# A change to a kernel

A Trainium2 kernel in raw Bass. Each change is traced through the code before it is run; then its result is given, and at the end why.

## The inputs

From the reference program:

~~~python
kernel_name = 'mk_flamingo_gated_d4_seqx_r8_8a6472'
~~~

The reference program's inputs, by name, type and shape:

~~~text
x: float32 [4, 512, 128]
ctx_1024: float32 [4, 77, 128]
mask_BxSxS2_bk0: bool [4, 512, 77]
mask_Bx1x1xS2_bf1: bool [4, 1, 1, 77]
g_xattn: float32 [4]
g_ffn: float32 [4]
L0_xattn_Wq: float32 [128, 128]
L0_xattn_bq: float32 [128]
L0_xattn_Wk: float32 [128, 128]
L0_xattn_bk: float32 [128]
L0_xattn_Wv: float32 [128, 128]
L0_xattn_bv: float32 [128]
L0_xattn_Wo: float32 [128, 128]
L0_xattn_bo: float32 [128]
L0_ffn_router_w: float32 [128, 8]
L0_ffn_router_b: float32 [8]
L0_ffn_expert_w: float32 [8, 128, 128]
L0_ffn_expert_b: float32 [8, 128]
L1_xattn_Wq: float32 [128, 128]
L1_xattn_Wk: float32 [128, 128]
L1_xattn_Wv: float32 [128, 128]
L1_xattn_gq: float32 [128]
L1_xattn_bq: float32 [128]
L1_xattn_gk: float32 [128]
L1_xattn_bk: float32 [128]
L1_xattn_gv: float32 [128]
L1_xattn_bv: float32 [128]
L1_ffn_gate_w: float32 [8, 128]
L1_ffn_wg: float32 [8, 512, 128]
L1_ffn_bg: float32 [8, 512]
L1_ffn_wi: float32 [8, 512, 128]
L1_ffn_bi: float32 [8, 512]
L1_ffn_wo: float32 [8, 128, 512]
L1_ffn_bo: float32 [8, 128]
L2_xattn_Wq: float32 [128, 1024]
L2_xattn_bq: float32 [1024]
L2_xattn_Wk: float32 [128, 1024]
L2_xattn_bk: float32 [1024]
L2_xattn_Wv: float32 [128, 1024]
L2_xattn_bv: float32 [1024]
L2_xattn_Wo: float32 [1024, 128]
L2_xattn_bo: float32 [128]
L2_ffn_g1: float32 [128]
L2_ffn_Wq: float32 [128, 128]
L2_ffn_Wdkv: float32 [128, 64]
L2_ffn_Wuk: float32 [64, 128]
L2_ffn_Wuv: float32 [64, 128]
L2_ffn_Wo: float32 [128, 128]
L2_ffn_g2: float32 [128]
L2_ffn_gate_w: float32 [128, 8]
L2_ffn_w1: float32 [8, 128, 256]
L2_ffn_w2: float32 [8, 256, 128]
L3_xattn_w_q: float32 [128, 128]
L3_xattn_b_q: float32 [128]
L3_xattn_w_k: float32 [128, 128]
L3_xattn_b_k: float32 [128]
L3_xattn_w_v: float32 [128, 128]
L3_xattn_b_v: float32 [128]
L3_xattn_w_o: float32 [128, 128]
L3_xattn_b_o: float32 [128]
L3_ffn_Wp1: float32 [128, 128]
L3_ffn_bp1: float32 [128]
L3_ffn_Wp2: float32 [128, 8]
L3_ffn_bp2: float32 [8]
L3_ffn_W1: float32 [8, 128, 256]
L3_ffn_b1: float32 [8, 256]
L3_ffn_W2: float32 [8, 256, 128]
L3_ffn_b2: float32 [8, 128]
L3_ffn_Wo: float32 [128, 128]
L3_ffn_bo: float32 [128]
~~~

## The kernel

This version passes the check below. Parts that the changes do not touch are left out, as marked.

~~~python
import numpy as np
import concourse.bass as bass
from concourse import mybir
from contextlib import ExitStack
F32 = mybir.dt.float32
BF16 = mybir.dt.bfloat16
F16 = mybir.dt.float16
I32 = mybir.dt.int32
U8 = mybir.dt.uint8
ALU = mybir.AluOpType
ACT = mybir.ActivationFunctionType
AX = mybir.AxisListType
B, S, D = 4, 512, 128
KEYS = 77
H, HD = 16, 8
HD2 = 64
P = 128
TB = S // P
NT = B * TB
HK = H * KEYS
CK = B * KEYS
NC = -(-HK // P)
# ... lines 23 to 35 left out
LN_EPS, RMS_EPS = 1e-5, 1e-6
X0, F0, X1, F1, X2, MLA, MOE, X3, F3 = range(9)
KV1 = 2
ROUNDS = {X0: 1, F0: 1, X1: 2, F1: 1, X2: 1, MLA: 2, MOE: 1, X3: 1, F3: 1}
TURNED = {X0: 1, F0: 1, X1: 2, F1: 1, X2: 1, MLA: 1, MOE: 1, X3: 1, F3: 1}
def before(table, s, kv):
    return sum(B * table[i] for i in range(s)) + (kv if s > X1 else 0)
ROUND0 = {s: before(ROUNDS, s, KV1) + (KV1 if s == X1 else 0) for s in range(9)}
TURN0 = {s: before(TURNED, s, KV1) + (KV1 if s == X1 else 0) for s in range(9)}
X_NEW = {X0: NT, F0: B + NT, X1: NT, F1: B + NT * E, X2: NT, MLA: B, MOE: NT * E, X3: B + NT, F3: B}
XNEW0 = {s: 2 + sum(X_NEW[i] for i in range(s)) for s in range(10)}
LAYER = {X0: 0, X1: 1, X2: 2, X3: 3}
# ... lines 48 to 54 stand in the diff
class Tile:
    def __init__(self, g, u, k):
        self.k = k
        self.n = k if g is None else g * u + k
        self.group = k // TB if g is None else (g + k // TB if u == TB else None)
    def slot(self, m):
        return self.k % m
def skewed_loop(eng, steps, total, unroll):
# ... lines 63 to 84 left out
GROUPS = {
    "a": [("ident", P), ("hm", H), ("desc", E), ("gates", 8), ("ctxT", CK),
# ... lines 87 to 104 left out
def build(nc, x_in, packed, w_ffn1, w_moe, w_ffn3, rope, mask1, mask3, out):
    ctx = ExitStack()
    with ctx:
        def sb(name, shape, dt=F32):
            return ctx.enter_context(nc.sbuf_tensor(name, shape, dt))
        def sem(name):
            return ctx.enter_context(nc.semaphore(name))
        W = sb("W", [P, PACKED])
        def w(name, rows=P):
            a, n = PLACE[name]
            return W[0:rows, a:a + n]
        x = sb("x", [P, NT, D])
        FT = sb("FT", [P, B * S])
        xn_s = sb("xn_s", [P, TB, D])
        xnT_s = sb("xnT_s", [P, S])
        q1_s = sb("q1_s", [P, S])
        oT_s = (q1_s, xnT_s)
        qs = sb("qs", [P, 2, P])
        KBD = sb("KBD", [P, B, HK])
        VW = sb("VW", [P, B, NC, D])
        VBD = sb("VBD", [P, HK])
        att = sb("att", [P, 4, HK])
        PT = sb("PT", [P, 2, NC, P])
        C = sb("C", [P, B * HK])
        U = sb("U", [P, 3 * E * HID1])
        mask_u8 = sb("mask_u8", [P, NT * KEYS], U8)
        mask3_u8 = sb("mask3_u8", [P, CK], U8)
        bo3 = sb("bo3", [P, D])
        identb = sb("identb", [P, P], BF16)
        cmaskb = sb("cmaskb", [P, HK], BF16)
        diagb = sb("diagb", [P, P], BF16)
        tg = sb("tg", [P, 8])
        stats = sb("stats", [P, NT, 6])
        mv = sb("mv", [P, NT, 2])
# ... lines 139 to 144 stand in the diff
        ri = sb("ri", [P, 2, H])
        negm = sb("negm", [P, 2, TB])
        rec = sb("rec", [P, TB])
        o_sum = sb("o_sum", [P, TB, VE])
        w_all = sb("w_all", [P, NT, E])
        w_c = sb("w_c", [P, TB, E])
        G3 = sb("G3", [P, 6, B, E])
        hp_s = sb("hp_s", [P, B])
        chosen = sb("chosen", [P, B], I32)
        r_s = PT[:, 0, 0:TB, :]
        att_flat = att[:, :, :].rearrange("p a n -> p (a n)")
        wT_s = att_flat[0:E, 2 * HK:2 * HK + B * S].rearrange("e (i p) -> e i p", p=P)
        wT_c = PT[0:E, 0, 0:TB, :]
        G = att[:, :, :].rearrange("p a n -> p (a n)")[:, 0:12 * NT * E].rearrange("p (k t e) -> p k t e", k=12, e=E)
        xn_at = (xn_s, PT[:, 1, 4:8, :])
        VBD_at = (VBD[:, :], att[:, 3, :])
        mask3_f = att[:, 1, 0:CK]
        kT_s = att[:, 0, 0:CK]
        vT_s = PT[:, 0, 0:4, :].rearrange("p c n -> p (c n)")[:, 0:CK]
# ... lines 164 to 168 left out
        y = U[:, 9100:9100 + NT * D].rearrange("p (t d) -> p t d", d=D)
        cosT = U[:, 11264:11264 + S]
        sinT = U[:, 11264 + S:11264 + 2 * S]
        WG1 = U[:, 0:E * HID1].rearrange("p (e n) -> p e n", e=E)
        WI1 = U[:, E * HID1:2 * E * HID1].rearrange("p (e n) -> p e n", e=E)
        WO1 = U[:, 2 * E * HID1:3 * E * HID1].rearrange("p (e j d) -> p e j d", e=E, d=D)
        bgi = sb("bgi", [P, 2, E, J1])
        W1M = U[:, 0:E * HID2].rearrange("p (e n) -> p e n", e=E)
        W2M = U[:, E * HID2:2 * E * HID2].rearrange("p (e j d) -> p e j d", e=E, d=D)
        W3F = U[:, 4096:4096 + E * SEL].rearrange("p (e n) -> p e n", e=E)
        mneg = C[:, 0:NT * KEYS].rearrange("p (t k) -> p t k", k=KEYS)
# ... lines 180 to 186 stand in the diff
        nb3 = C[:, 0:B * HK // 2].bitcast(BF16).rearrange("p (b n) -> p b n", b=B)
        qh = VBD[:, 0:2 * S].rearrange("p (a n) -> p a n", a=2)
        Pm = att[:, :, :].rearrange("p a n -> p (a n)")[:, 0:2 * TB * S].rearrange("p (a i n) -> p a i n", a=2, i=TB)
        o_s = C[:, B * S:2 * B * S].rearrange("p (t d) -> p t d", d=D)
        c_s = C[:, B * S:2 * B * S]
        R0 = 12 * NT * E
        sg = att_flat[:, R0:R0 + 2 * S].rearrange("p (a n) -> p a n", a=2)
        hh = att_flat[:, R0 + 2 * S:R0 + 4 * S].rearrange("p (a n) -> p a n", a=2)
        sel = att[:, 0:2, 0:SEL]
        hh3 = att_flat[:, 2 * HK:2 * HK + 2 * J2 * S].rearrange("p (a f n) -> p a f n", a=2, f=J2)
        wide = PT[:, :, 0:E, :]
        hsum = PT[:, :, E, :]
        ps = ctx.enter_context(nc.psum_tensor("ps", [P, 8, BANK], F32))
# ... lines 200 to 204 left out
        s_stats, s_aggr, s_ve, s_rstd, s_xn = map(sem, ("stats_done", "aggregated", "var_eps", "rstd_done", "normed"))
# ... lines 206 to 212 left out
        y_set, nb_set, mneg_set, scratch = sem("y_set"), sem("nb_set"), sem("mneg_set"), sem("scratch")
# ... lines 214 to 219 left out
        m_scores, m_rowmax, m_expd, m_probsT_ps, m_probsT, m_attn, m_rec, m_normed = map(
            sem, ("m_scores", "m_rowmax", "m_expd", "m_probsT_ps", "m_probsT", "m_attn", "m_rec", "m_normed"))
# ... lines 222 to 224 left out
        v_chain, v_split = sem("v_chain"), sem("v_split")
# ... lines 226 to 235 left out
        def tiles_before(s):
            return LAYER[s] * NT
# ... lines 238 to 243 left out
        def turn_bank(s, b):
            return 5 if s in (X0, F0, F1, MOE) and b % 2 == 1 else 7
        def tok(b, i, n=1):
            return bass.ds(b * TB + i, n)
        def cols(b, n=S):
# ... lines 249 to 268 left out
        def _(sp):
            for sm, n in CREDITS:
                sp.sem_inc(sm, n)
            def load(dst, src, g):
                sp.dma_start(dst, src).then_inc(ld[g], 16)
# ... lines 274 to 287 left out
            load(U[:, 11264:11264 + 2 * S], rope, "rope")
            sp.wait_ge(x_new, XNEW0[MLA])
            load(U[:, 4096:4096 + E * SEL], w_ffn3, "f3")
            for b in range(B):
                sp.wait_ge(x_new, XNEW0[F3] + b + 1)
                sp.dma_start(out[b * S:(b + 1) * S, :].rearrange("(t p) d -> p t d", p=P),
# ... lines 294 to 296 left out
        def _(pe):
            mm = pe.matmul
            ident = w("ident")
# ... lines 300 to 304 left out
            def turn(nth, rounds, rows=P, s=None, b=0):
                pe.wait_ge(s_xn, TB * rounds)
                two = s is not None and turn_bank(s, 1) != 7
                pe.wait_ge(turned_sb, nth if two else nth + 1)
                bank = 7 if s is None else turn_bank(s, b)
                for i in range(TB):
                    t = pe.transpose(ps[:, bank, i * rows:(i + 1) * rows], xn_at[nth % 2][0:rows, i, :],
                                     ident[0:rows, 0:rows])
                t.then_inc(turned, 1)
            def prepare(s, after):
                starts(pe, s)
                first = B if s == MLA else 0
                ahead = 1 if turn_bank(s, 1) != 7 else 0
                if s in WARM:
                    pe.wait_ge(turned_sb, TURN0[s] + 1)
                    keep_warm(WARM[s])
                for b in range(B + ahead):
                    if b < B:
                        if b == 0 and ahead:
                            pe.wait_ge(turned_sb, TURN0[s] + 1)
                        turn(TURN0[s] + b, ROUND0[s] + first + b + 1, s=s, b=b)
                    if after is not None and b >= ahead:
                        after(b - ahead)
            def turned_copied(s, b):
                pe.wait_ge(turned_sb, TURN0[s] + b + 2)
# ... lines 330 to 335 left out
            def weighted_bias(n, rows):
                pe.wait_ge(w_ready, n + 1)
                for b in range(B):
                    for i in range(TB):
                        t = pe.transpose(ps[0:E, 2 + b, i * P:(i + 1) * P], w_all[:, b * TB + i, :], ident)
                    t.then_inc(wT_ps, 1)
                for b in range(B):
                    pe.wait_ge(wT_sb, n * B + b + 1)
                    for i in range(TB):
                        t = mm(ps[:, 2 + b, i * D:(i + 1) * D], wT_s[:, b * TB + i, :], rows, start=True, stop=True)
                    t.then_inc(wb_ps, 1)
            def fold_values(s, wo, b):
                n = FOLD[s] * B + b
                pe.wait_ge(vbd, n + 1)
                pe.wait_ge(vw_sb, n + 1)
                for c in range(NC):
                    m = P if c < NC - 1 else LAST
                    t = mm(ps[0:m, fold_bank(s, b) + c // 4, (c % 4) * D:(c % 4 + 1) * D], VBD_at[b % 2][:, c * P:c * P + m], wo,
                           start=True, stop=True)
                t.then_inc(vw_ps, 1)
            def keys_values(s):
                starts(pe, s)
                if s in (X0, X3):
# ... lines 359 to 364 left out
                        mm(ps[:, 2, 0:CK], w("rot"), kT_s, start=True, stop=True).then_inc(kv_ps, 1)
                        pe.wait_ge(kv_chain, 3)
                    fold_values(s, w(f"{l}wo"), 0)
                elif s == X1:
                    for b in range(B):
                        t = mm(ps[0:KEYS, b // 2, (b % 2) * 2 * D:(b % 2 + 1) * 2 * D],
                               w("ctxT")[:, b * KEYS:(b + 1) * KEYS], w("1wkv"), start=True, stop=True)
# ... lines 372 to 378 stand in the diff
                        if u >= 6:
                            pe.wait_ge(kv_sb, KV_SB0[X2] + u - 5)
                        wt = w("2wk") if u % 2 == 0 else w("2wv")
                        c = u // 2
                        mm(ps[:, u % 6, 0:CK], wt[:, c * D:(c + 1) * D], w("ctxT"), start=True, stop=True)\
                            .then_inc(kv_ps, 1)
                    keep_warm(WARM_FOLD)
                    pe.wait_ge(kv_sb, KV_SB0[X2] + H)
                    for u in range(3 * H):
# ... lines 388 to 391 left out
                        rows = slice(r, r + HD2)
                        lhs = (w("2wqT")[rows, c * D:(c + 1) * D],
                               w("2b")[rows, c:c + 1].to_broadcast([HD2, P]),
                               w("2wo")[rows, c * D:(c + 1) * D])[k]
                        rhs = (kT2, kT2, vT2)[k][rows, c, :]
# ... lines 397 to 399 left out
                    for b in range(B):
                        if b >= 2:
                            pe.wait_ge(fold_act, 3 * H // 2 + b - 1)
                        for c in range(NC):
                            m = P if c < NC - 1 else LAST
                            k = 3 * (b % 2) + c // 4
                            t = pe.transpose(ps[0:m, k, (c % 4) * D:(c % 4 + 1) * D], VWT[:, b, c * P:c * P + m],
                                             ident)
                        t.then_inc(fold_ps, 1)
            def cross(s):
                n0 = tiles_before(s)
                def score(t):
                    pe.wait_ge(staged, t.n + n0 + 1)
                    if s in (X1, X2):
                        pe.wait_ge(scores_read, t.n + (LAYER[s] - 1) * NT + 1)
                    else:
                        pe.wait_ge(shifted, t.n + n0 + 1)
# ... lines 417 to 426 left out
                def turn_probs(t):
                    pe.wait_ge(probs, t.n + n0 + 3)
                    if isinstance(t.n, int) and t.n == 0 and s in (X0, X3):
                        pe.wait_ge(vw_sb, (FOLD[s] + 1) * B + 1)
                    for k in range(3):
                        pe.wait_ge(probsT, t.n * 3 + 3 * n0 + k + 1)
                        for c in range(4 * k, min(4 * k + 4, NC)):
                            m = P if c < NC - 1 else LAST
                            q = pe.transpose(ps[0:m, 3 + k, (c % 4) * P:(c % 4 + 1) * P],
                                             att[:, 2 + t.slot(2), c * P:c * P + m], ident)
# ... lines 437 to 439 left out
                def late_fold(t):
                    if s in (X0, X3) and isinstance(t.n, int) and t.n + 2 < B:
                        fold_values(s, w(f"{LAYER[s]}wo"), t.n + 2)
                def product(t):
                    pe.wait_ge(x_new, t.n + XNEW0[s] + (B if s == X3 else 0) - 1)
                    for k in range(3):
                        pe.wait_ge(probsT, t.n * 3 + 3 * n0 + k + 4)
                        for c in range(4 * k, min(4 * k + 4, NC)):
                            m = P if c < NC - 1 else LAST
                            q = mm(ps[:, 6 + t.slot(2), 0:D], PT[0:m, t.slot(2), c, :],
# ... lines 450 to 463 left out
                skewed_loop(pe, [(score, 0), (late_fold, 0), (product, 3), (turn_probs, 2)], NT, TB)
            def experts(s, J, wg, wi, wo):
                units = E * J
                u0 = UNIT0[s]
                bias = 1 if s == F1 else 0
# ... lines 469 to 471 left out
                def chunk(c):
                    def up(u):
                        e, j = divmod(u, J)
                        if s == F1:
# ... lines 476 to 479 left out
                        if wi is not None:
# ... lines 481 to 483 left out
                    def down(u):
                        e, j = divmod(u, J)
                        if s == F1:
# ... lines 487 to 496 left out
                    for u in range(1, units):
                        up(u)
                        if s == F1 and u == 1:
                            pe.wait_ge(scratch_w, c + 1)
                            for i in range(TB):
                                t = pe.transpose(ps[0:E, 6, i * P:(i + 1) * P], w_c[:, i, :], ident)
                            t.then_inc(wT_ps, 1)
                        down(u - 1)
                        if s == F1 and u == 2:
# ... lines 506 to 517 left out
            fold_values(X0, w("0wo"), 1)
# ... lines 519 to 526 left out
                    m = mm(ps[:, 6 * t.slot(2) + c, :], qs[:, t.slot(2), :], w("0we")[:, c * BANK:(c + 1) * BANK],
                           start=True, stop=True)
                m.then_inc(e0_ps, 1)
            skewed_loop(pe, [(experts0, 0)], NT, TB)
            keys_values(X1)
            def q1(b):
                turned_copied(X1, b)
                for i in range(TB):
# ... lines 535 to 541 stand in the diff
            cross(X1)
            prepare(F1, lambda b: route(F1, b, w("1gw")))
            pe.wait_ge(ld["f1"], 16)
            experts(F1, J1, WG1, WI1, WO1)
            keys_values(X2)
            prepare(X2, None)
            cross(X2)
            pe.wait_ge(ld["d"], 16)
            def latents(b):
                turned_copied(MLA, b)
                mm(ps[:, 6, :], w("mwq"), xnT_s[:, :], start=True, stop=True).then_inc(mla_ps, 1)
                mm(ps[0:LAT, 5, :], w("mwd"), xnT_s[:, :], start=True, stop=True).then_inc(mla_ps, 1)
            prepare(MLA, latents)
            for b in range(B):
                pe.wait_ge(mla_sb, b * 2 + 2)
                for i in range(TB):
                    t = mm(ps[:, b, i * D:(i + 1) * D], c_s[0:LAT, b * S + i * P:b * S + (i + 1) * P], w("mwuv", LAT),
                           start=True, stop=True)
                t.then_inc(v_ps, 1)
                pe.wait_ge(mla_sb, 2 * B)
                if b >= 2:
                    pe.wait_ge(mla_sb, 2 * B + b - 1)
                mm(ps[:, 4 + 2 * (b % 2), :], w("mwuk", LAT), c_s[0:LAT, b * S:(b + 1) * S], start=True, stop=True)\
                    .then_inc(mla_ps, 1)
            pe.wait_ge(mla_sb, 3 * B)
            pe.wait_ge(v_split, B)
            pe.wait_ge(ones_set, 2)
            pe.wait_ge(bf_done, 3)
            def score(t):
                n = t.n
                b, _ = batch_and_head(t)
                pe.wait_ge(head_q, n + 1)
                for i in range(TB):
                    pe.wait_ge(m_expd, n * 4 + i + 1)
                    z = (i + 1) * P
                    mm(ps[:, i, i * P:z], identb[:, :], diagb[:, :], start=True, stop=False, skip_group_check=True)
                    mm(ps[:, i, 0:z], qh[:, t.slot(2), i * P:(i + 1) * P], KT[:, bass.ds(b * S, z)], start=False, stop=True,
                       skip_group_check=True).then_inc(m_scores, 1)
            def turn_probs(t):
                n = t.n
                for k in range(3):
                    pe.wait_ge(m_probsT, n * 3 + k + 1)
                    for c in range(4 * k, min(4 * k + 4, len(BLOCKS))):
# ... lines 585 to 587 left out
                        q = pe.transpose(ps[:, 4 + k, (c % 4) * P:(c % 4 + 1) * P],
                                         Pm[:, t.slot(2), i, j * P:(j + 1) * P], ident)
# ... lines 590 to 603 left out
            for b in range(B):
                for i in range(TB):
                    t = pe.transpose(ps[:, b, i * P:(i + 1) * P], o_s[:, b * TB + i, :], ident)
# ... lines 607 to 613 left out
            prepare(MOE, lambda b: route(MOE, b, w("mgw")))
            pe.wait_ge(ld["moe"], 16)
            experts(MOE, J2, W1M, None, W2M)
            keys_values(X3)
            def q3(b):
# ... lines 619 to 623 left out
                mm(ps[:, 3 + b % 3, :], w("rot"), FT[:, b * S:(b + 1) * S], start=True, stop=True).then_inc(rot_ps, 1)
            prepare(X3, q3)
            fold_values(X3, w("3wo"), 1)
            cross(X3)
            prepare(F3, None)
            pe.wait_ge(turned_sb, TURN0[F3] + B + 1)
            mm(ps[:, 6, 0:B], w("wp1"), FT[:, S - 1:B * S:S], start=True, stop=True).then_inc(pol, 1)
# ... lines 631 to 641 left out
            def down3(t):
# ... lines 643 to 649 left out
                pe.wait_ge(x_new, t.n + XNEW0[F3])
# ... lines 651 to 655 left out
        def _(act):
# ... lines 657 to 659 left out
            def turned_copy(s, b, k, copies):
                act.wait_ge(turned, TURN0[s] + k * B + b + 2)
                for dst, scale, bias in copies:
                    if bias is not None:
                        t = go(dst, ps[:, turn_bank(s, b), :], ACT.Identity, scale=scale, bias=bias)
                    elif scale is not None:
                        t = go(dst, ps[:, turn_bank(s, b), :], ACT.Copy, scale=scale)
                    else:
                        t = go(dst, ps[:, turn_bank(s, b), :], ACT.Copy)
# ... lines 669 to 675 left out
            def fold_values(s, b):
                n = b + FOLD[s] * B
                act.wait_ge(vw_ps, n + 3)
                copy_vw(b, fold_bank(s, b)).then_inc(vw_sb, 1)
            def keys_values(s):
                starts(act, s)
                if s in (X0, X3):
# ... lines 683 to 685 left out
                    go(kT_s, ps[:, 0, 0:CK], ACT.Identity, bias=b_[:, 1:2]).then_inc(kv_sb, 1)
                    act.wait_ge(kv_ps, KV_PS0[s] + 2)
                    go(vT_s, ps[:, 1, 0:CK], ACT.Identity, bias=b_[:, 2:3]).then_inc(kv_sb, 1)
                    fold_values(s, 0)
                elif s == X1:
                    act.wait_ge(ld["b"], 16)
                    gb = w("1gb")
                    for r, dst in enumerate((kT_s, vT_s)):
# ... lines 694 to 700 stand in the diff
                        c = u // 2
                        act.wait_ge(kv_ps, KV_PS0[X2] + u + 1)
                        k = 8 if u % 2 == 0 else 16
                        go((kT2 if u % 2 == 0 else vT2)[:, c, :], ps[:, u % 6, 0:CK], ACT.Identity,
                           bias=w("2b")[:, k + c:k + c + 1]).then_inc(kv_sb, 1)
                    for u in range(0, 3 * H, 2):
                        act.wait_ge(fold_ps, u + 1)
                        go(folded(u), ps[:, u % 6, 0:CK].rearrange("p (b k) -> p b k", k=KEYS), ACT.Copy)\
# ... lines 709 to 712 left out
            def cross(s, scale):
                n0 = tiles_before(s)
                def stage(t):
                    act.wait_ge(scores, t.n + n0 + 1)
                    go(qs[:, t.slot(2), :], FT[:, bass.ds(t.n * P, P)], ACT.Copy).then_inc(staged, 1)
                def exponent(t):
                    act.wait_ge(shifted, t.n + n0 + 2)
                    act.wait_ge(probsT_ps, t.n * 3 + 3 * n0 + 3)
                    go(att[:, 2 + t.slot(2), :], att[:, t.slot(2), :], ACT.Exp, scale=scale).then_inc(expd, 1)
                def evacuate(t):
                    act.wait_ge(attn_out, t.n + n0 + 1)
                    for k in range(3):
                        act.wait_ge(probsT_ps, t.n * 3 + 3 * n0 + k + 7)
                        if k < 2:
                            go(PT[:, t.slot(2), 4 * k:4 * k + 4, :].rearrange("p c n -> p (c n)"), ps[:, 3 + k, :],
                               ACT.Copy).then_inc(probsT, 1)
                        else:
                            go(PT[:, t.slot(2), 8, :], ps[:, 5, 0:P], ACT.Copy)
                            go(PT[0:LAST, t.slot(2), 9, :], ps[0:LAST, 5, P:2 * P], ACT.Copy).then_inc(probsT, 1)
                def late_fold(t):
                    if s in (X0, X3) and isinstance(t.n, int) and t.n + 2 < B:
                        fold_values(s, t.n + 2)
                skewed_loop(act, [(stage, 0), (evacuate, 3), (exponent, 1), (late_fold, 0)], NT, TB)
            def gate_exp(n, chain, src, dst):
                act.wait_ge(gate_chain, chain)
                go(dst, src, ACT.Exp).then_inc(exp_gate, 1)
# ... lines 739 to 743 left out
            def hidden(s, J, dst):
                units = E * J
                u0 = UNIT0[s]
                with act.Fori(0, B) as c:
                    for u in range(units):
                        e, j = divmod(u, J)
                        if s == F1 and u == 2:
# ... lines 751 to 753 left out
                        if s == F1:
                            act.wait_ge(gated, c * units + u0 + u + 1)
                            go(dst[:, u % 2, :], ps[:, u % 2, :], ACT.Silu, bias=bgi[:, 0, e, j:j + 1]).then_inc(silu, 1)
                        else:
                            act.wait_ge(down_ps, c * units + u0 + u + 1)
                            go(dst[:, u % 2, :], ps[:, u % 2, :], ACT.Silu).then_inc(silu, 1)
# ... lines 760 to 764 left out
            fold_values(X0, 1)
# ... lines 766 to 770 left out
            gate_exp(0, 3, G[:, 1, :, :], G[:, 2, :, :])
            copy_wT(0)
            def stage0(t):
                act.wait_ge(e0_ps, t.n + 1)
                go(qs[:, t.slot(2), :], FT[:, bass.ds(t.n * P, P)], ACT.Copy).then_inc(e0_staged, 1)
            act.wait_ge(turned_sb, TURN0[F0] + B + 1)
            skewed_loop(act, [(stage0, 0)], NT, TB)
# ... lines 778 to 784 stand in the diff
            act.wait_ge(turned_sb, TURN0[X1] + 2 * B + 1)
            cross(X1, 1.0)
            starts(act, F1)
            for b in range(B):
                turned_copy(F1, b, 0, [(FT[:, cols(b)], None, None)])
            gate_exp(1, TOP1 + 12, G[:, 10, :, 0:1], G[:, 11, :, 0:1])
            act.wait_ge(ld["bgi"], 16)
            hidden(F1, J1, sg)
# ... lines 793 to 795 left out
            act.wait_ge(turned_sb, TURN0[X2] + B + 1)
            cross(X2, HD2 ** -0.5)
            starts(act, MLA)
            act.wait_ge(ld["d"], 16)
            for b in range(B):
                turned_copy(MLA, b, 0, [(xnT_s[:, :], w("mg")[:, 0:1], None)])
# ... lines 802 to 836 left out
            starts(act, MOE)
            for b in range(B):
                turned_copy(MOE, b, 0, [(FT[:, cols(b)], w("mg")[:, 1:2], None)])
            gate_exp(2, TOP1 + TOP2 + 12, G[:, 10, :, 0:1], G[:, 11, :, 0:1])
            hidden(MOE, J2, hh)
# ... lines 842 to 846 left out
            fold_values(X3, 1)
            act.wait_ge(roped, B)
            cross(X3, HD ** -0.5)
            starts(act, F3)
            for b in range(B):
                turned_copy(F3, b, 0, [(FT[:, cols(b)], None, None)])
# ... lines 853 to 862 left out
                act.wait_ge(r3_ps, t.n + 1)
                wait(act, o3_ps, t.n)
                go(r_s[:, :, :].rearrange("p i d -> p (i d)"), ps[:, 2, :], ACT.Identity,
                   bias=sel[:, t.slot(2), SEL - 1:SEL]).then_inc(r3_sb, 1)
            skewed_loop(act, [(gelu3, 0), (result3, 1)], B, 2)
        @block.gpsimd
        def _(pool):
# ... lines 870 to 879 stand in the diff
            def block_values(s, b):
                pool.wait_ge(vw_ps, b + FOLD[s] * B + 1)
                tt(heads(VBD_at[b % 2]), vT_s[:, b * KEYS:(b + 1) * KEYS].unsqueeze(1).to_broadcast([P, H, KEYS]),
                   over_keys(w("hm")), ALU.mult).then_inc(vbd, 1)
            def values_and_roots(s):
                starts(pool, s)
                if s == X1:
                    for r in range(KV1):
                        root(ROUND0[X1] - KV1 + r, r)
# ... lines 889 to 897 stand in the diff
                def normalize(t):
                    pool.wait_ge(recip, t.n + n0 + 1)
                    p = heads(att[:, 2 + t.slot(2), :])
                    tt(p, p, over_keys(ri[:, t.slot(2), :]), ALU.mult).then_inc(probs, 1)
                skewed_loop(pool, [(normalize, 0)], NT, TB)
            pool.wait_ge(ld["a"], 16)
            values_and_roots(X0)
            cross(X0)
            pool.wait_ge(ld["m1"], 16)
            pool.tensor_scalar(C[:, 0:NT * KEYS], mask_u8[:, :], 1.0e9, -1.0e9, ALU.mult, ALU.add).then_inc(mneg_set, 1)
            roots(F0)
            values_and_roots(X1)
            roots(X1, 1)
            cross(X1)
            roots(F1)
# ... lines 913 to 924 stand in the diff
                tt(qh[:, t.slot(2), :], FT[:, cols(b)], w("hm")[:, bass.ds(h, 1)].to_broadcast([P, S]), ALU.mult)\
                    .then_inc(head_q, 1)
            skewed_loop(pool, [(head_queries, 0)], B * H, 2)
            starts(pool, MOE)
            roots(MOE)
            pool.wait_ge(ld["m3"], 16)
            for b in range(B):
                t = pool.tensor_scalar(heads(nb3[:, b, :]),
                                       mask3_u8[:, b * KEYS:(b + 1) * KEYS].unsqueeze(1).to_broadcast([P, H, KEYS]),
                                       -NEG, NEG, ALU.mult, ALU.add)
            t.then_inc(nb_set, 1)
            values_and_roots(X3)
            cross(X3)
            roots(F3)
        @block.vector
        def _(dve):
# ... lines 941 to 952 stand in the diff
                    tt(msq[0:rows, at], mean, mean, ALU.mult).then_inc(scratch, 1)
                    dve.wait_ge(scratch, rms)
# ... lines 955 to 968 stand in the diff
            def xn_of(nth, rows=P):
                return lambda i: xn_at[nth % 2][0:rows, i, :]
            def rows_of(t, b):
                return lambda i: t[:, b * TB + i, :]
            def norm_x(s):
                for b in range(B):
# ... lines 975 to 985 stand in the diff
                starts(dve, s)
                dst = KBD[:, :, :].rearrange("p b (h k) -> p b h k", k=KEYS)
                if s == X1:
                    dve.wait_ge(turned_sb, TURN0[X1])
                elif s == X0:
                    dve.wait_ge(kv_sb, 1)
                for b in range(B):
                    t = tt(dst[:, b], kT_s[:, b * KEYS:(b + 1) * KEYS].unsqueeze(1).to_broadcast([P, H, KEYS]),
                           over_keys(w("hm")), ALU.mult)
                t.then_inc(kbd, 1)
            def add_output_bias(s):
# ... lines 997 to 1000 left out
                tt(VW[:, :, 0, :], VW[:, :, 0, :], w(f"{LAYER[s]}bo").unsqueeze(1).to_broadcast([P, B, D]), ALU.add)\
                    .then_inc(vw_bo, 1)
            def cross(s):
                n0 = tiles_before(s)
                def shift(t):
                    a = heads(att[:, t.slot(2), :])
                    dve.wait_ge(scores, t.n + n0 + 3)
                    dve.wait_ge(expd, t.n + n0 + 1)
                    src = heads(flat[:, 0:HK])
                    if s == X1:
                        m = mneg[:, bass.ds(t.n, 1), :].to_broadcast([P, H, KEYS])
                        stt(a, src, HD ** -0.5, m, ALU.mult, ALU.add).then_inc(scores_read, 1)
                    if s == X2:
                        tt(att[:, t.slot(2), :], flat[:, 0:HK], batch(C[:, :].rearrange("p (b n) -> p b n", b=B), t.group), ALU.add)\
                            .then_inc(scores_read, 1)
                    if s in (X1, X2):
                        src = a
                        dve.wait_ge(scores_read, t.n + (LAYER[s] - 1) * NT + 2)
                    v.tensor_reduce(mx[:, t.slot(2), :], src, AX.X, ALU.max).then_inc(rowmax, 1)
                    dve.wait_ge(rowmax, t.n + n0 + 1)
                    tt(a, src, over_keys(mx[:, t.slot(2), :]), ALU.subtract).then_inc(shifted, 1)
                def total(t):
                    dve.wait_ge(expd, t.n + n0 + 3)
                    v.tensor_reduce(rs[:, t.slot(2), :], heads(att[:, 2 + t.slot(2), :]), AX.X, ALU.add)\
                        .then_inc(rowsum, 1)
                    dve.wait_ge(rowsum, t.n + n0 + 1)
                    dve.wait_ge(probs, t.n + n0 + 1)
                    v.reciprocal(ri[:, t.slot(2), :], rs[:, t.slot(2), :]).then_inc(recip, 1)
                def update(t):
                    dve.wait_ge(attn_out, t.n + n0 + 3)
                    xt = x[:, bass.ds(t.n, 1), :].rearrange("p t d -> p (t d)")
                    stt(xt, ps[:, 6 + t.slot(2), 0:D], tg[:, LAYER[s]:LAYER[s] + 1], xt, ALU.mult, ALU.add)\
# ... lines 1033 to 1036 left out
                skewed_loop(dve, [(shift, 0), (total, 1), (late_bias, 0), (update, 3)], NT, TB)
            def gate(s, n, base, tanh):
# ... lines 1039 to 1041 left out
                wide_ = lambda a: a.to_broadcast([P, NT, E])
                desc = w("desc").unsqueeze(1).to_broadcast([P, NT, E])
                lg = ps[:, 6, 0:NT * E].rearrange("p (i e) -> p i e", e=E)
                dve.wait_ge(router_ps, (n + 1) * B)
                def first_largest(src, k, m, m2):
                    c.link(v.tensor_reduce(one(m), src, AX.X, ALU.max))
                    c.link(tt(g(k), src, wide_(one(m)), ALU.subtract))
                    c.link(stt(g(k + 1), g(k), 0.0, desc, ALU.is_ge, ALU.mult))
# ... lines 1050 to 1052 left out
                if s == F0:
                    c.link(tt(g(0), lg, w("0rb").unsqueeze(1).to_broadcast([P, NT, E]), ALU.add))
                    c.link(v.tensor_reduce(one(0), g(0), AX.X, ALU.max))
                    c.link(tt(g(1), g(0), wide_(one(0)), ALU.subtract))
                    c.link(stt(g(5), g(1), 0.0, desc, ALU.is_ge, ALU.mult))
# ... lines 1058 to 1060 left out
                    c.link(v.tensor_reduce(one(2), g(2), AX.X, ALU.add))
                    c.link(v.reciprocal(one(3), one(2)))
                    stt(w_all[:, :, :], g(5), tanh, wide_(one(3)), ALU.mult, ALU.mult).then_inc(w_ready, 1)
# ... lines 1064 to 1068 left out
                c.link(stt(g(6), oh1, NEG, g(0), ALU.mult, ALU.add))
                c.link(v.tensor_reduce(one(2), g(6), AX.X, ALU.max))
                c.link(tt(g(7), g(6), wide_(one(2)), ALU.subtract))
                c.link(stt(g(8), g(7), 0.0, desc, ALU.is_ge, ALU.mult))
# ... lines 1073 to 1077 left out
                c.link(ts(one(4), ex, 1.0, None, ALU.add))
                c.link(v.reciprocal(one(5), one(4)))
                if tanh is not None:
                    c.link(ts(one(5), one(5), tanh, None, ALU.mult))
                c.link(tt(one(6), ex, one(5), ALU.mult))
                c.link(tt(g(7), oh1, wide_(one(5)), ALU.mult))
                c.link(tt(g(8), g(8), wide_(one(6)), ALU.mult))
                tt(w_all[:, :, :], g(7), g(8), ALU.add).then_inc(w_ready, 1)
                dve.wait_ge(w_ready, n + 1)
                assert c.k == (TOP2 if s == F1 else TOP2N), c.k
            def add_weighted_bias(n):
                for b in range(B):
                    dve.wait_ge(wb_ps, n * B + b + 1)
                    xb = x[:, tok(b, 0, TB), :]
                    tt(xb, xb, ps[:, 2 + b, :].rearrange("p (i d) -> p i d", d=D), ALU.add).then_inc(x_new, 1)
            def experts(s, J, acc):
                units = E * J
                u0 = UNIT0[s]
                bias = 1 if s == F1 else 0
                per = E * TB + bias
                x0 = XNEW0[s]
                w0 = 0 if s == F1 else B
                dve.wait_ge(w_ready, 3 if s == MOE else 2)
                with dve.Fori(0, B) as c:
# ... lines 1102 to 1104 left out
                    def gate_unit(u):
# ... lines 1106 to 1108 left out
                        stt(hh[:, u % 2, :], ps[:, 2 + u % 2, :], bgi[:, 1, e, j:j + 1], sg[:, u % 2, :],
                            ALU.add, ALU.mult).then_inc(gated, 1)
                    def add_expert(e):
                        dve.wait_ge(down_ps, c * units + u0 + (e + 1) * J + 2)
                        if s == F1 and e == 0:
                            dve.wait_ge(wb_ps, c + B + 1)
                            xb = x[:, tok(c, 0, TB), :]
                            tt(xb, xb, ps[:, 7, :].rearrange("p (i d) -> p i d", d=D), ALU.add).then_inc(x_new, 1)
                        if e + bias >= 1:
                            dve.wait_ge(x_new, c * per + bias + e * TB + x0)
                        for i in range(TB):
                            a = row(acc, c, i)
                            stt(a, ps[:, 4 + e % 2, i * D:(i + 1) * D], w_c[:, i, e:e + 1], a, ALU.mult, ALU.add)\
                                .then_inc(x_new, 1)
                    for e in range(E):
                        for j in range(J):
                            if s == F1:
# ... lines 1126 to 1130 left out
            v.tensor_copy(identb[:, :], w("ident")).then_inc(bf_done, 1)
# ... lines 1132 to 1141 left out
            def weigh_experts(t):
# ... lines 1143 to 1146 left out
                tt(wide[:, t.slot(2)], ys, wt, ALU.mult).then_inc(e0_read, 1)
            def sum_experts(t):
                dve.wait_ge(e0_read, t.n + 3)
                dve.wait_ge(x_new, t.n + XNEW0[F0] + B - 1)
                v.tensor_reduce(hsum[:, t.slot(2), :], wide[:, t.slot(2)].rearrange("p e d -> p d e"), AX.X, ALU.add)\
                    .then_inc(e0_summed, 1)
            def add_experts(t):
                dve.wait_ge(e0_summed, t.n + 3)
                xt = x[:, bass.ds(t.n, 1), :].rearrange("p t d -> p (t d)")
                tt(xt, xt, hsum[:, t.slot(2), :], ALU.add).then_inc(x_new, 1)
            dve.wait_ge(x_new, XNEW0[F0] + B)
            skewed_loop(dve, [(weigh_experts, 0), (sum_experts, 1), (add_experts, 2)], NT, TB)
# ... lines 1159 to 1161 left out
            n0, t0 = ROUND0[X1], TURN0[X1]
            for r in range(KV1):
                moments(n0 - KV1 + r, kv[r], r, rows=KEYS)
            for r in range(KV1):
                normed(n0 - KV1 + r, t0 - KV1 + r, kv[r], xn_of(t0 - KV1 + r, KEYS), r, rows=KEYS)
            dve.wait_ge(s_xn, TB * n0)
            norm_x(X1)
            block_keys(X1)
            for b in range(B):
                dve.wait_ge(q_ps, b + B + 1)
                moments(n0 + B + b, lambda i: ps[:, 3 + b, i * D:(i + 1) * D], b)
            for b in range(B):
                normed(n0 + B + b, t0 + B + b, lambda i: ps[:, 3 + b, i * D:(i + 1) * D], xn_of(t0 + B + b), b)
            dve.wait_ge(mneg_set, 1)
            cross(X1)
            starts(dve, F1)
            norm_x(F1)
            gate(F1, 1, TOP1, tg[:, 5:6])
            dve.wait_ge(ld["bgi"], 16)
            experts(F1, J1, x)
            starts(dve, X2)
            for b in range(B):
                moments(ROUND0[X2] + b, rows_of(x, b), b)
# ... lines 1185 to 1189 left out
            v.tensor_copy(heads(cmaskb[:, :]), w("2cm").unsqueeze(1).to_broadcast([P, H, KEYS])).then_inc(bf_done, 1)
            v.tensor_copy(diagb[:, :], w("mcm")).then_inc(bf_done, 1)
            for b in range(B):
                normed(ROUND0[X2] + b, TURN0[X2] + b, rows_of(x, b), xn_of(TURN0[X2] + b), b)
            add_output_bias(X2)
            dve.wait_ge(fold_dve, 3 * H // 2)
            cross(X2)
            starts(dve, MLA)
# ... lines 1198 to 1207 stand in the diff
                heads_of = lambda a: a.rearrange("p (t h d) -> p t h d", h=H, d=HD)
                piece = lambda k: VP[:, b * TB:(b + 1) * TB, :, k, 0:HD]
                c.link(v.tensor_copy(piece(0), heads_of(ps[:, b, :])))
                c.link(tt(heads_of(v_rest), heads_of(ps[:, b, :]), piece(0), ALU.subtract))
                c.link(v.tensor_copy(piece(1), heads_of(v_rest)))
                tt(piece(2), heads_of(v_rest), piece(1), ALU.subtract).then_inc(v_split, 1)
                dve.wait_ge(v_split, b + 1)
            def maxima(t):
# ... lines 1216 to 1220 left out
            def low_half(t):
                n = t.n
                for k in range(3):
# ... lines 1224 to 1227 left out
                    stt(low, ps[:, 4 + k, 0:m * P], PSCALE, high, ALU.mult, ALU.subtract).then_inc(m_probsT, 1)
            def divide(t):
# ... lines 1230 to 1233 left out
                v.tensor_reduce(o_sum[:, :, :], o, AX.X, ALU.add).then_inc(m_summed, 1)
                dve.wait_ge(m_summed, n + 2)
                v.reciprocal(rec[:, :].unsqueeze(2), o_sum[:, :, HD:VE]).then_inc(m_rec, 1)
                dve.wait_ge(m_rec, n + 1)
                b, h = batch_and_head(t)
                tt(o_s[:, tok(b, 0, TB), bass.ds(h * HD, HD)], o_sum[:, :, 0:HD],
                   rec[:, :].unsqueeze(2).to_broadcast([P, TB, HD]), ALU.mult).then_inc(m_normed, 1)
            skewed_loop(dve, [(divide, 3), (maxima, 0), (low_half, 1)], B * H, 2)
            for b in range(B):
                dve.wait_ge(yo_ps, b + 1)
# ... lines 1244 to 1250 stand in the diff
            dve.wait_ge(ld["e"], 16)
            dve.wait_ge(ld["m3"], 16)
            dve.wait_ge(ld["rope"], 16)
            dve.wait_ge(kv_ps, KV_PS0[X3] + 3)
            c = Chain(dve, kv_chain)
            perb = lambda a: a.rearrange("p (b k) -> p b k", k=KEYS)
            table = lambda a: a[:, 0:KEYS].unsqueeze(1).to_broadcast([P, B, KEYS])
            c.link(v.tensor_copy(mask3_f[:, :], mask3_u8[:, :]))
            c.link(tt(perb(kA_s), perb(kT_s), table(cosT), ALU.mult))
            c.link(tt(perb(kB_s), perb(ps[:, 2, 0:CK]), table(sinT), ALU.mult))
            c.link(tt(kA_s, kA_s, kB_s, ALU.add))
            c.link(tt(kT_s, kA_s, mask3_f[:, :], ALU.mult))
            for b in range(B):
                xb, yb = x[:, tok(b, 0, TB), :], y[:, tok(b, 0, TB), :]
                stt(xb, yb, tg[:, 6:7], xb, ALU.mult, ALU.add).then_inc(x_new, 1)
# ... lines 1266 to 1269 left out
            for b in range(B):
                dve.wait_ge(rot_ps, b + 1)
                c.link(tt(rope_a, FT[:, cols(b)], cosT, ALU.mult))
                c.link(tt(rope_b, ps[:, 3 + b % 3, :], sinT, ALU.mult))
                tt(FT[:, cols(b)], rope_a, rope_b, ALU.add).then_inc(roped, 1)
                dve.wait_ge(roped, b + 1)
            cross(X3)
            starts(dve, F3)
            ts(bo3[:, :], w("3fbo"), 0.3, None, ALU.mult).then_inc(y_set, 1)
            dve.wait_ge(y_set, 1)
            for b in range(B):
                moments(ROUND0[F3] + b, rows_of(x, b), b)
            for b in range(B):
                dve.wait_ge(y_set, max(b, 1))
                nth = TURN0[F3] + b
                normed(ROUND0[F3] + b, nth, rows_of(x, b), xn_of(nth), b)
                dve.wait_ge(s_xn, TB * (ROUND0[F3] + b + 1))
                tt(y[:, b * TB:(b + 1) * TB, :], xn_at[nth % 2][:, :, :],
                   bo3[:, :].unsqueeze(1).to_broadcast([P, TB, D]), ALU.add).then_inc(y_set, 1)
# ... lines 1289 to 1294 left out
            c.link(tt(G3[:, 0, :, :], lg, of(w("bp2")), ALU.add))
            c.link(v.tensor_reduce(one(0), G3[:, 0, :, :], AX.X, ALU.max))
            c.link(tt(G3[:, 1, :, :], G3[:, 0, :, :], one(0).to_broadcast([P, B, E]), ALU.subtract))
            c.link(stt(G3[:, 5, :, :], G3[:, 1, :, :], 0.0, of(w("desc")), ALU.is_ge, ALU.mult))
            c.link(v.tensor_reduce(one(1), G3[:, 5, :, :], AX.X, ALU.max))
            c.link(ts(G3[:, 4, :, 0:1], one(1), -1.0, float(E), ALU.mult, ALU.add))
            c.link(ts(chosen[:, :].unsqueeze(2), G3[:, 4, :, 0:1], float(E - 1), 0.0, ALU.min, ALU.max))
            expert = [nc.values_load(chosen[0:1, b:b + 1], engines=[mybir.EngineType.DVE], min_val=0, max_val=E - 1,
                                     skip_runtime_bounds_check_because="chosen is clamped to the experts above")
# ... lines 1304 to 1310 left out
            def finish(t):
                dve.wait_ge(o3_ps, t.n + 1)
                xb, yb = x[:, t.n * TB:(t.n + 1) * TB, :], y[:, t.n * TB:(t.n + 1) * TB, :]
                c.link(stt(yb, ps[:, 3, :].rearrange("p (i d) -> p i d", d=D), 0.3, yb, ALU.mult, ALU.add))
                stt(xb, yb, tg[:, 7:8], xb, ALU.mult, ALU.add).then_inc(x_new, 1)
# ... lines 1316 to 1326 left out
def _pack(i):
    f = np.float32
    ident = np.eye(P, dtype=f)
# ... lines 1330 to 1336 left out
    v = {
        "ident": ident,
# ... lines 1339 to 1366 left out
def _rope():
    f = np.float32
    inv = (f(10000.0) ** (np.arange(0, HD, 2, dtype=f) / f(HD))).astype(f)
    theta = (np.arange(S, dtype=f)[:, None] / inv).astype(f)
    theta = np.tile(np.repeat(theta, 2, axis=1), (1, H)).T
    return np.ascontiguousarray(np.concatenate([np.cos(theta), np.sin(theta)], 1).astype(f))
def kernel(**inputs):
# ... lines 1374 to 1384 left out
    arrays = {
        "x": i["x"].reshape(B * S, D),
# ... lines 1387 to 1401 left out
    out = nc.dram_tensor("out_x", (B * S, D), F32, kind="ExternalOutput").ap()
# ... lines 1403 to 1405 left out
    return r.results[0]["out_x"].reshape(B, S, D)
~~~

## The check

Each version is built for the chip and then run in the instruction-level simulator with its race detector on. The run must end, and the outputs must be finite and agree with the reference within bounds. A version can fail by a data race, a semaphore race, a deadlock, NaN or inf, wrong values, a read of memory that it has not written, or a refusal by the build. The simulator fills memory that was never written with NaN and refuses most reads of bytes that still belong to an earlier tile.

## Change 1, to the kernel above

~~~diff
--- before.py
+++ after.py
@@ -48,7 +48,7 @@
 KV_PS0 = {X0: 0, X1: 2, X2: 3, X3: 3 + H}
 KV_SB0 = {X0: 0, X2: 2, X3: 2 + H}
 FOLD = {X0: 0, X1: 1, X3: 2}
-WARM = {F1: 10, MLA: 24, MOE: 10, F3: 10}
+WARM = {F1: 10, MLA: 18, MOE: 10, F3: 10}
 WARM_FOLD = 4
 UNIT0 = {F1: 0, MOE: B * E * J1}
 BLOCKS = [(i, j) for i in range(TB) for j in range(i + 1)]
@@ -139,6 +139,7 @@
         ve = sb("ve", [P, NT])
         msq = sb("msq", [P, NT])
         rstd = sb("rstd", [P, NT])
+        rrms = sb("rrms", [P, NT])
         minus_half = sb("minus_half", [P, TB])
         mx = sb("mx", [P, 2, H])
         rs = sb("rs", [P, 2, H])
@@ -180,7 +181,7 @@
         KT = C[:, 0:B * S]
         VP = KBD[:, :, :].rearrange("p b n -> p (b n)")[:, 0:NT * H * PIECES * VE // 2].bitcast(BF16)\
             .rearrange("p (t h c d) -> p t h c d", h=H, c=PIECES, d=VE)
-        v_rest = VBD[:, 0:S]
+        v_rest = PT[:, 0, 0:4, :].rearrange("p c n -> p (c n)")
         PH = PT[:, :, :, :].rearrange("p a c n -> p (a c n)").bitcast(F16)\
             .rearrange("p (a l c n) -> p a l c n", a=2, l=2, n=P)
         rope_a, rope_b = PT[:, 0, 4:8, :].rearrange("p c n -> p (c n)"), PT[:, 1, 0:4, :].rearrange("p c n -> p (c n)")
@@ -372,7 +373,6 @@
                     t.then_inc(kv_ps, 1)
                     for r in range(KV1):
                         turn(TURN0[X1] - KV1 + r, ROUND0[X1] - KV1 + r + 1, rows=KEYS)
-                    fold_values(s, ident, 0)
                 else:
                     pe.wait_ge(ld["c"], 16)
                     for u in range(H):
@@ -535,7 +535,7 @@
                     t = mm(ps[:, 3 + b, i * D:(i + 1) * D], xnT_s[:, i * P:(i + 1) * P], w("1wq"), start=True, stop=True)
                 t.then_inc(q_ps, 1)
             prepare(X1, q1)
-            for b in range(1, B):
+            for b in range(B):
                 fold_values(X1, ident, b)
             for b in range(B):
                 turn(TURN0[X1] + B + b, ROUND0[X1] + B + b + 1)
@@ -694,7 +694,6 @@
                         act.wait_ge(turned, TURN0[X1] - KV1 + r + 2)
                         go(dst, ps[:, 7, 0:CK], ACT.Identity, scale=gb[:, 2 + 2 * r:3 + 2 * r],
                            bias=gb[:, 3 + 2 * r:4 + 2 * r]).then_inc(turned_sb, 1)
-                    fold_values(s, 0)
                 else:
                     act.wait_ge(ld["c"], 16)
                     for u in range(H):
@@ -778,7 +777,7 @@
             keys_values(X1)
             for b in range(B):
                 turned_copy(X1, b, 0, [(xnT_s[:, :], None, None)])
-            for b in range(1, B):
+            for b in range(B):
                 fold_values(X1, b)
             for b in range(B):
                 turned_copy(X1, b, 1, [(FT[:, cols(b)], w("1gb")[:, 0:1], w("1gb")[:, 1:2])])
@@ -870,10 +869,10 @@
             tt = pool.tensor_tensor
             pool.memset(minus_half[:, :], -0.5).then_inc(consts, 1)
             pool.wait_ge(consts, 1)
-            def root(n, b):
+            def root(n, b, var=ve, out=rstd):
                 pool.wait_ge(s_ve, n + 1)
                 at = slice(b * TB, (b + 1) * TB)
-                tt(rstd[:, at], ve[:, at], minus_half[:, :], ALU.pow).then_inc(s_rstd, 1)
+                tt(out[:, at], var[:, at], minus_half[:, :], ALU.pow).then_inc(s_rstd, 1)
             def roots(s, k=0):
                 for b in range(B):
                     root(ROUND0[s] + k * B + b, b)
@@ -889,9 +888,10 @@
                     pool.wait_ge(turned_sb, TURN0[X1] + 1)
                 else:
                     pool.wait_ge(kv_sb, KV_SB0[s] + 2)
-                block_values(s, 0)
+                if s != X1:
+                    block_values(s, 0)
                 roots(s)
-                for b in range(1, B):
+                for b in range(0 if s == X1 else 1, B):
                     block_values(s, b)
             def cross(s):
                 n0 = tiles_before(s)
@@ -913,12 +913,12 @@
             roots(X2)
             cross(X2)
             starts(pool, MLA)
+            roots(MLA)
+            for b in range(B):
+                root(ROUND0[MLA] + B + b, b, msq, rrms)
             pool.memset(VP[:, :, :, 0, HD:VE], 1.0).then_inc(ones_set, 1)
             pool.memset(VP[:, :, :, 1:PIECES, HD:VE], 0.0).then_inc(ones_set, 1)
-            roots(MLA)
-            roots(MLA, 1)
             pool.wait_ge(mla_sb, 3 * B)
-            pool.wait_ge(v_split, B)
             def head_queries(t):
                 b, h = batch_and_head(t)
                 pool.wait_ge(m_scores, t.n * 4 + 4)
@@ -941,12 +941,13 @@
             v = nc.vector
             tt, ts, stt = v.tensor_tensor, v.tensor_scalar, v.scalar_tensor_tensor
             def moments(n, src, b, rms=None, rows=P):
+                counted = n - (B if n >= ROUND0[MLA] + B else 0)
                 for i in range(TB):
                     v.bn_stats(stats[0:rows, b * TB + i, :], src(i)).then_inc(s_stats, 1)
-                dve.wait_ge(s_stats, TB * (n + 1))
+                dve.wait_ge(s_stats, TB * (counted + 1))
                 for i in range(TB):
                     v.bn_aggr(mv[0:rows, b * TB + i, :], stats[0:rows, b * TB + i, :]).then_inc(s_aggr, 1)
-                dve.wait_ge(s_aggr, TB * (n + 1))
+                dve.wait_ge(s_aggr, TB * (counted + 1))
                 at = slice(b * TB, (b + 1) * TB)
                 mean, var = mv[0:rows, at, 0], mv[0:rows, at, 1]
                 if rms is not None:
@@ -955,14 +956,14 @@
                     stt(ve[0:rows, at], msq[0:rows, at], RMS_EPS, var, ALU.add, ALU.add).then_inc(s_ve, 1)
                 else:
                     ts(ve[0:rows, at], var, LN_EPS, None, ALU.add).then_inc(s_ve, 1)
-            def normed(n, n_turn, src, dst, b, rms=False, rows=P):
+            def normed(n, n_turn, src, dst, b, rms=None, rows=P):
                 dve.wait_ge(s_rstd, n + 1)
                 if n_turn is not None:
                     wait(dve, turned, n_turn)
                 for i in range(TB):
                     k = b * TB + i
-                    if rms:
-                        ts(dst(i), src(i), rstd[0:rows, k:k + 1], None, ALU.mult).then_inc(s_xn, 1)
+                    if rms is not None:
+                        ts(dst(i), src(i), rms[0:rows, k:k + 1], None, ALU.mult).then_inc(s_xn, 1)
                     else:
                         ts(dst(i), src(i), mv[0:rows, k, 0:1], rstd[0:rows, k:k + 1], ALU.subtract, ALU.mult)\
                             .then_inc(s_xn, 1)
@@ -975,11 +976,9 @@
                     moments(ROUND0[s] + b, rows_of(x, b), b)
                 for b in range(B):
                     normed(ROUND0[s] + b, TURN0[s] + b, rows_of(x, b), xn_of(TURN0[s] + b), b)
-            def norm_y(s, n, rms0):
+            def norm_y(s, n, rms):
                 for b in range(B):
-                    moments(n + b, rows_of(y, b), b, rms=rms0 + b + 1)
-                for b in range(B):
-                    normed(n + b, TURN0[s] + b, rows_of(y, b), xn_of(TURN0[s] + b), b, rms=True)
+                    normed(n + b, TURN0[s] + b, rows_of(y, b), xn_of(TURN0[s] + b), b, rms=rms)
             def row(t, b, i):
                 return t[:, tok(b, i), :].rearrange("p t d -> p (t d)")
             def block_keys(s):
@@ -1198,10 +1197,16 @@
             n0 = ROUND0[MLA]
             for b in range(B):
                 moments(n0 + b, rows_of(x, b), b)
+            dve.wait_ge(s_rstd, n0 + B)
+            tt(msq[:, :], rstd[:, :], rstd[:, :], ALU.mult).then_inc(scratch, 1)
+            dve.wait_ge(scratch, 1)
+            tt(msq[:, :], msq[:, :], mv[:, :, 1], ALU.mult).then_inc(scratch, 1)
+            dve.wait_ge(scratch, 2)
+            ts(msq[:, :], msq[:, :], RMS_EPS, None, ALU.add).then_inc(s_ve, B)
             for b in range(B):
                 normed(n0 + b, None, rows_of(x, b), rows_of(y, b), b)
             dve.wait_ge(s_xn, TB * (n0 + B))
-            norm_y(MLA, n0 + B, 0)
+            norm_y(MLA, n0 + B, rrms)
             c = Chain(dve, v_chain)
             for b in range(B):
                 dve.wait_ge(v_ps, b + 1)
@@ -1244,7 +1249,9 @@
                 yb = y[:, tok(b, 0, TB), :]
                 tt(yb, yb, ps[:, 4 + b, :].rearrange("p (i d) -> p i d", d=D), ALU.add).then_inc(x_new, 1)
             starts(dve, MOE)
-            norm_y(MOE, ROUND0[MOE], B)
+            for b in range(B):
+                moments(ROUND0[MOE] + b, rows_of(y, b), b, rms=b + 3)
+            norm_y(MOE, ROUND0[MOE], rstd)
             gate(MOE, 2, TOP1 + TOP2, None)
             experts(MOE, J2, y)
             starts(dve, X3)
~~~

### Trace

1. The hunks, in order.
- `WARM[MLA]` 24 to 18: dummy PE work.
- New `rrms` `[P, NT]`: 16 fp32, 64 bytes a partition.
- `v_rest` moves from `VBD[:, 0:S]` to `PT[:, 0, 0:4, :]`.
- PE `keys_values(X1)`: fold 0 removed. The loop after `prepare(X1, q1)` becomes `range(B)`. ACT has the same pair of edits.
- Pool `root` takes `var`, `out`.
- Pool `values_and_roots(X1)`: `roots` now precedes block values 0..3.
- Pool MLA: roots precede the memsets, the second round reads `msq` and writes `rrms`, and the `v_split` wait is gone.
- `moments`: `counted` for `s_stats` and `s_aggr`. `normed`: `rms` is now a tensor.
- `norm_y` loses its moments.
- DVE MLA: three `msq` instructions, `scratch` 1 and 2, `s_ve` +B.
- DVE MOE: explicit moments with `rms=b + 3`.

2. WARM and space. `keep_warm(WARM[s])` still follows `pe.wait_ge(turned_sb, TURN0[s] + 1)`; only its count falls. The 64 bytes of `rrms` are small growth.

3. X1 fold counts. `FOLD[X1]` is 1, so n = 4..7. ACT waits `vw_ps, n + 3` after n + 1 PE increments, which implies a credit of 2. PE waits `vw_sb, n + 1`, a credit of 1. Both sides still do four folds for X1, so `vw_ps`, `vw_sb` and `vbd` end at the same values, and `turn_probs` and X3 meet the same counts.

4. Does the new order deadlock? Pool does the two kv roots, waits `turned_sb, TURN0[X1] + 1` (both kv copies), then takes `roots(X1)`, fed by DVE's `norm_x(X1)`. DVE has no `vbd` wait on that path. PE finishes `prepare(X1, q1)` from `s_xn` and ACT's `turned_copy`; ACT reaches its copies without waiting for a fold. Then Pool block 0 waits `vw_ps` 5 (6 present after X0), block 1 waits 6, block 2 waits 7 (X1 fold 0 done) and block 3 waits 8 (fold 1). PE and ACT are by then in their fold loops. No cycle.

5. Does block 0 overwrite something live? `VBD_at[0]` was last read by X0's fold 2. `vw_ps >= 5` with two credits means folds 0, 1 and 2 are complete. Block 1 uses `att[:, 3, :]` and waits for 6, so fold 3 is complete. `vT_s` was already needed after `prepare` for b = 1..3, so its lifetime is not stretched. It is `PT[:, 0, 0:4]`, while the odd normed buffer is `PT[:, 1, 4:8]`: disjoint.

6. Which banks does fold 0 meet now? `q1` leaves results in `ps[:, 3 + b]`, banks 3..6, which DVE reads later. Fold 0 is now written after them. The body of `fold_bank` is left out. Folds 1, 2 and 3 of the starting version already ran while banks 3..6 were live, each spanning three banks, so a bank rule by parity puts b = 0 with b = 2, at a safe base. The kv results in banks 0 and 1 were read before the kv `s_xn` that PE's kv `turn` waits for. Nothing printed shows a clash; this rests on the unseen helper treating b = 0 like b = 2.

7. `v_rest` in PT. Who else uses `PT[:, 0, 0:4]` then? X2's `product` read it. DVE writes `v_rest` only after `dve.wait_ge(v_ps, b + 1)`, and the v matmuls follow X2's products on PE; the Trainium skill's TensorE page says matmuls complete in program order. `PH` aliases the region, but its writers need score results, and PE does `pe.wait_ge(v_split, B)` before the first score. The last DVE read of `v_rest` is the `piece(2)` instruction that increments `v_split`. The next b writes `v_rest` after `dve.wait_ge(v_split, b + 1)`. The view is 512 contiguous elements, 4 × 16 × 8 as `heads_of` needs. Lines 802 to 836 are left out, so an ACT use of PT there cannot be read.

8. The dropped Pool wait. `qh` is `VBD[:, 0:2 * S]`; the wait protected the old `v_rest`. `VBD` no longer has that user, and FT readiness remains `pool.wait_ge(mla_sb, 3 * B)`. The two slots of `qh` are still held by `m_scores, t.n * 4 + 4`.

9. The memsets are later. The readers' gate is `pe.wait_ge(ones_set, 2)`, still present. They touch columns HD:VE and DVE touches 0:HD, so the bytes are disjoint. DVE waits for neither memset, and Pool's roots before them depend only on `s_ve`.

10. MLA `s_ve` and `s_rstd`, with n0 = `ROUND0[MLA]`. Four moments bring `s_ve` to n0+4; Pool roots bring `s_rstd` to n0+4. DVE waits exactly that, `dve.wait_ge(s_rstd, n0 + B)`, before reading `rstd`. The last instruction adds 4, giving n0+8. Pool's second roots wait n0+5..n0+8, all met at once with all of `msq` written. `s_rstd` ends at n0+8 and `norm_y` waits n0+5..n0+8. MOE starts at n0+8 because `ROUNDS[MLA]` is 2.

11. Is an increment of 4 legal on a compute instruction? The Trainium skill's overview says compute semaphores increment by 1, as opposed to 16 for DMA. `then_inc` takes a count and `sp.sem_inc(sm, n)` also passes one, but no other printed compute instruction carries more than 1. The printed lines show no refusal; this remains a residual doubt.

12. Hazards on `msq`. First write: it is followed by `dve.wait_ge(scratch, 1)`. The second read-modify-write is followed by wait 2; the third signals Pool through `s_ve`. This matters because the Trainium skill's VectorE page says that DRAIN does not make a same-engine read-after-write safe; each dependent pair has its wait. `mv[:, :, 1]` was ordered by the last `s_aggr` wait. MOE's rewrite of `msq` comes after `normed` waited `s_rstd` n0+8, so Pool has finished reading. `rrms` is written by Pool before `normed` reads it under that same wait.

13. Values. y is (x − mean)·rstd, so its mean is zero and its mean square var·rstd². The added `RMS_EPS` and the power −0.5 give the RMS factor, which the old path computed from moments of y. y itself is ready by `dve.wait_ge(s_xn, TB * (n0 + B))`.

14. `counted`. MLA's second round adds no `bn_stats`. For MOE b = 0, n = n0+8, counted = n0+4: n0+4 rounds came before, so the wait 4·(n0+5) is the exact total. For b = 3, counted = n0+7 and 4·(n0+8) again matches. First-round MLA has n ≤ n0+3, unshifted. X3 and F3 stay shifted by B, correctly.

15. `scratch`. The old calls used 1..4 then 5..8, so it starts MLA at zero. Now 1 and 2 are MLA's, and MOE's `b + 3` gives 3..6, one per moments. No later printed line waits on it. MOE passes `rstd`, filled by `roots(MOE)` from `ve`; MOE moments overwrite `stats` and `mv` after all MLA readers were waited for through `s_aggr`, `s_xn` and `scratch`.

16. Weighing. No fault follows from the printed lines. The riskiest new access is `v_rest` inside `PT`, closed by the `v_ps` wait before it and PE's `v_split` wait after it. The remaining doubts are the increment of 4 and the left-out uses of PT and `fold_bank`. The forecast is a pass.

Verdict before the run: it passes the check (chance of passing: 87 in 100).

### Result

The version passed the check.

## Why change 1 passed

A near version failed with a data race:

~~~text
PsumBankConflict: PSUM bank conflict (core 0): PE WRITE(ps) and the earlier DVE READ(ps) both use PSUM bank 0, partitions 0-31, and nothing orders them: the earlier instruction is DVE instruction #1065 and engine PE is only synchronized with DVE instructions through #1063.
Prior Instruction I-7540 : DVE TensorTensor wait:S[v_chain]>=1 out=[dt.float32@PT_set:[[2560, 128], [1, 512]]] in=[dt.float32@ps_set:[[4096, 128], [1, 512]], dt.bfloat16@KBD_set:[[9856, 128], [27, 64], [1, 8]]] op=AluOpType.subtract  update:S[v_chain]++1
[cut]
~~~

From that version to this one:

~~~diff
--- before.py
+++ after.py
@@ -565,4 +565,5 @@
                     .then_inc(mla_ps, 1)
             pe.wait_ge(mla_sb, 3 * B)
+            pe.wait_ge(v_split, B)
             pe.wait_ge(ones_set, 2)
             pe.wait_ge(bf_done, 3)
~~~

The easiest break is the handover from the MLA value split to the scores. DVE reads `ps[:, b, :]`, banks 0 to 3, writes `VP`, and finishes each b with `.then_inc(v_split, 1)`. The score loop then writes `ps[:, i, ...]`, the same four banks. The change deletes Pool's `pool.wait_ge(v_split, B)`, which used to hold `head_q`, and so each score, behind the split. What remains is PE's own `pe.wait_ge(v_split, B)`, placed before `def score(t)`.

The near version lacks exactly that PE line. Its message gives I-7540, a DVE subtract reading `ps` bank 0, writing 512 floats to `PT` and also reading bf16 `KBD`. That is the `v_rest` instruction for b = 0. PE was synchronized only through DVE #1063, and the read is #1065. The PE writer is not named; the first score matmul into bank 0 is likely. `mla_sb`, `ones_set` and `bf_done` do not show that DVE has finished these reads.

The deciding rule is the message's: PE write and DVE read of one bank and the same partitions need an order. The Trainium skill's PSUM page agrees and gives `PSUM_COLLISION` on the chip. The kernel before the change had both waits. `VP` and `v_rest` (aliased by `PH`) look less exposed: DVE issues `maxima` and `low_half`, on which the probabilities depend, only after the split loop and its `v_split` waits (their bodies are partly left out; not run).

The trace in hindsight. The forecast was right. Step 7 decided it by quoting `pe.wait_ge(v_split, B)` before the first score, but used it only for `v_rest` inside `PT`. Step 8 explained the dropped Pool wait by the old `v_rest` and left out its second effect: through `head_q` it also kept the scores off banks 0 to 3. So the line was found, while the PSUM conflict was not considered. Steps 6 and 7 rested on the left-out body of `fold_bank` and left-out ACT lines; step 11 left open whether an increment of 4 builds. The pass settles these for the build and simulator only. The chip's behaviour with that increment is not run.

To carry over. When a change drops a semaphore wait on one engine because a buffer moved, list everything that wait ordered indirectly, PSUM banks included, and find the remaining wait on the engine that writes those banks.
